# A change to a kernel

A Trainium2 kernel in raw Bass. Each change is traced through the code before it is run; then its result is given, and at the end why.

## The inputs

The reference program's inputs, by name, type and shape:

~~~text
x: float32 [8, 128, 256]
fside_S2_0: float32 [128]
ctx_2048: float32 [8, 128, 256]
mask_SxS2_bc0: bool [128, 128]
mask_BxS2_bk0: bool [8, 128]
L0_attn_Wq: float32 [256, 256]
L0_attn_Wk: float32 [256, 256]
L0_attn_Wv: float32 [256, 256]
L0_attn_Wo: float32 [256, 256]
L0_attn_bo: float32 [256]
L0_xattn_k: float32 [16, 256]
L0_ffn_shared_w1: float32 [2, 256, 176]
L0_ffn_shared_b1: float32 [2, 176]
L0_ffn_shared_w2: float32 [2, 176, 256]
L0_ffn_shared_b2: float32 [2, 256]
L0_ffn_routed_w1: float32 [16, 256, 176]
L0_ffn_routed_b1: float32 [16, 176]
L0_ffn_routed_w2: float32 [16, 176, 256]
L0_ffn_routed_b2: float32 [16, 256]
L0_ffn_centroids: float32 [16, 256]
L0_ffn_bias: float32 [16]
L1_attn_Wq: float32 [256, 256]
L1_attn_bq: float32 [256]
L1_attn_Wk: float32 [256, 256]
L1_attn_bk: float32 [256]
L1_attn_Wv: float32 [256, 256]
L1_attn_bv: float32 [256]
L1_attn_Wo: float32 [256, 256]
L1_attn_bo: float32 [256]
L1_xattn_Wq: float32 [256, 256]
L1_xattn_bq: float32 [256]
L1_xattn_Wk: float32 [64, 256]
L1_xattn_bk: float32 [64]
L1_xattn_Wv: float32 [64, 256]
L1_xattn_bv: float32 [64]
L1_xattn_Wo: float32 [256, 256]
L1_xattn_bo: float32 [256]
L1_ffn_router_w: float32 [32, 256]
L1_ffn_e_bias: float32 [32]
L1_ffn_W_gate: float32 [32, 256, 128]
L1_ffn_W_up: float32 [32, 256, 128]
L1_ffn_W_down: float32 [32, 128, 256]
L1_ffn_shared_gate: float32 [256, 256]
L1_ffn_shared_up: float32 [256, 256]
L1_ffn_shared_down: float32 [256, 256]
~~~

## The kernel

This version passes the check below. Parts that the changes do not touch are left out, as marked.

~~~python
from contextlib import ExitStack
import concourse.bass as bass
from concourse import mybir
from concourse.alu_op_type import AluOpType as ALU
ACT = mybir.ActivationFunctionType
AX = mybir.AxisListType
F32 = mybir.dt.float32
BF16 = mybir.dt.bfloat16
F16 = mybir.dt.float16
U8 = mybir.dt.uint8
U16 = mybir.dt.uint16
P = 128
B = 8
D = 256
DC = D // P
T = B * P
EPS = 1e-5
NEG = -1.0e30
FAR = -3.0e38
HF = 512
NH = T // HF
CH, CI = 16, 8
# ... lines 23 to 25 left out
NB0 = -(-F0 // P)
LAST0 = F0 - (NB0 - 1) * P
GROUP = 32
E1, I1, NG1, TKG, K1 = 32, 128, 8, 3, 4
CAP = -(-5 * T // (4 * E1))
SLOTS = E1 * CAP
SC = SLOTS // P
# ... lines 33 to 39 stand in the diff
    with ctx:
        def sb(name, shape, dt=F32):
            return ctx.enter_context(nc.sbuf_tensor(name, shape, dt))
        sems = {}
        def S(name):
            if name not in sems:
                sems[name] = ctx.enter_context(nc.semaphore(name))
            return sems[name]
        X = sb("X", [P, B, D])
        xn = sb("xn", [P, B, D])
# ... lines 50 to 56 stand in the diff
        identh = sb("identh", [P, P], F16)
        causal = sb("causal", [P, P], BF16)
        chgroup = sb("chgroup", [P, P])
        before = sb("before", [P, P], BF16)
        onesb = sb("onesb", [P, P], BF16)
        slot_iota = sb("slot_iota", [P, CAP])
        bbc = sb("bbc", [P, 5, D])
        small = sb("small", [P, NSMALL])
        skip = small[:, 0:1]
        bcol = small[:, 1:13].rearrange("p (a w) -> p a w", a=3)
        bias0 = small[:, 13:29]
        ebias = small[:, 29:61]
# ... lines 69 to 74 stand in the diff
        veps = sb("veps", [P, B])
# ... lines 76 to 82 stand in the diff
        W1 = R1[:, 0:DC * F0].rearrange("p (c f) -> p c f", c=DC)
        W2 = R1[:, DC * F0:DC * F0 + NB0 * D].rearrange("p (k d) -> p k d", k=NB0)
        EW = R1[:, 0:WRING * 3 * D].rearrange("p (e w) -> p e w", e=WRING)
        R2 = sb("R2", [P, 16384])
        pair = R2[:, 0:4096].bitcast(F16).rearrange("p (s c t) -> p s c t", s=4, c=DC)
        PTm = R2[:, 0:4096].rearrange("p (n h q) -> p n h q", n=4, h=8)
# ... lines 89 to 104 stand in the diff
        ub = R2[:, 6144:8192].rearrange("p (b d) -> p b d", b=B)
        wb = R2[:, 12288:14336].rearrange("p (b d) -> p b d", b=B)
        hid = R2[:, 0:1024].rearrange("p (n t) -> p n t", n=2)
        hg = R2[:, 1024:2048].rearrange("p (n t) -> p n t", n=2)
# ... lines 109 to 112 left out
        sel = wr0[:, 0:F0 // 2].bitcast(BF16)
# ... lines 114 to 146 left out
        VP = sb("VP", [P, 4096])
        VS = VP[:, :].rearrange("p (b h e) -> p b h e", b=B, h=16)
# ... lines 149 to 170 left out
        EW16 = [two_experts(t_) for t_ in (
# ... lines 172 to 175 left out
            wr0,
            PT[:, :, :].rearrange("p a k -> p (a k)"))]
        PS = ctx.enter_context(nc.psum_tensor("PS", [P, 8, 512], F32))
        def bank(i, n=512, parts=P):
            return PS[0:parts, i, 0:n]
# ... lines 181 to 202 stand in the diff
                return [(4 * (4 * gh + j) + 2 * rp + k, 32 * (2 * rp + k), 24, 4 * gh + j)
                        for k in range(2) for j in range(4)]
            return [(8 * (u % 2) + 2 * j + k, 64 * k, 48, 4 * (u % 2) + j) for k in range(2) for j in range(4)]
        def mask_of(c, b):
            return xmask[:, b, :] if c is CROSS else causal[:, :]
        def kv_head(c, h):
            return h // 4 if c["n"] == "ax" else h
# ... lines 210 to 252 stand in the diff
            load(b2cat[:, :], A["b2"], "b_e0")
            load(m8[:, :], A["masks"], "b_ax")
# ... lines 255 to 270 stand in the diff
            sp.wait_ge(S("stored"), 16 * B)
        @block.gpsimd
        def _(pool):
            chain = [0]
            def link(ins):
                chain[0] += 1
                ins.then_inc(S("pool_chain"), 1)
                pool.wait_ge(S("pool_chain"), chain[0])
# ... lines 279 to 297 left out
                g.tensor_tensor(X[:, b, :], X[:, b, :], bbc[:, c["ob"], :], ALU.add).then_inc(S("x_biased"), 1)
            def spreads(c, stage, then=None):
                upb = c["upb"]
                U = upb * B
# ... lines 302 to 311 left out
                            g.tensor_tensor(c["LM"][:, t % 3, 4 * k:4 * k + 4, :],
                                            mx[:, t % 4, 4 * k:4 * k + 4].unsqueeze(2).broadcast_to([P, 4, P]),
                                            mask_of(c, t // upb).unsqueeze(1).broadcast_to([P, 4, P]),
                                            ALU.subtract).then_inc(S("att_lm"), 1)
# ... lines 316 to 327 left out
            g.tensor_scalar(negidb[:, :], ident[:, :], -1.0, None, ALU.mult).then_inc(S("const"), 1)
# ... lines 329 to 331 left out
            g.tensor_copy(identh[:, :], ident[:, :]).then_inc(S("const"), 1)
            band(chgroup, chgroup[:, :].rearrange("p (a i) -> p a i", a=CH), 0, CI - 1,
                 [[-CI, CH], [0, CI]]).then_inc(S("const"), 1)
            link(g.memset(onesb[:, :], 1.0))
            g.affine_select(out=before[:, :], in_=onesb[:, :], compare_op=ALU.is_ge, fill=0.0, base=-1,
                            pattern=[[1, P]], channel_multiplier=-1).then_inc(S("const"), 1)
            g.iota(slot_iota[:, :], pattern=[[1, CAP]], base=-1000, channel_multiplier=0,
                   allow_small_or_imprecise_dtypes=True).then_inc(S("const"), 1)
            for b in range(B):
# ... lines 341 to 347 stand in the diff
                for m in range(DC):
                    v = xnT[:, m, :].rearrange("p (b c) -> p b c", b=B)[:, :, h * CI:(h + 1) * CI]
                    k = ctxT[:, m, :].rearrange("p (b c) -> p b c", b=B)[:, :, h * CI:(h + 1) * CI]
                    g.tensor_tensor(kv[:, h % 2, m, :].rearrange("p (b i j) -> p b i j", b=B, i=CI),
                                    v.unsqueeze(3).broadcast_to([P, B, CI, CI]),
                                    k.unsqueeze(2).broadcast_to([P, B, CI, CI]),
                                    ALU.mult).then_inc(S("kv_ready"), 1)
# ... lines 355 to 364 left out
            for half in range(NH):
                pool.wait_ge(S("xn16_hi"), half + 1)
                ts = slice(half * HF, (half + 1) * HF)
# ... lines 368 to 389 left out
            for j in range(NH * DC):
                half, ic = divmod(j, DC)
# ... lines 392 to 400 left out
        def _(act):
            s = nc.scalar
            chain = [0]
            def link(ins):
                chain[0] += 1
                ins.then_inc(S("act_chain"), 1)
                act.wait_ge(S("act_chain"), chain[0])
            def xnt(stage, b):
# ... lines 409 to 444 stand in the diff
                        if u >= 2:
                            act.wait_ge(S("att_t1"), past(c, "t1") + u - 1)
                        w = P if cross else 2 * P
                        s.activation(nT[:, u % 2, 0:w], bank(5, w), ACT.Copy).then_inc(S("att_nT"), 1)
                    u = t - 9
                    if 0 <= u < U and u % upb == upb - 1:
                        b = u // upb
                        act.wait_ge(S("att_t2"), past(c, "t2") + b + 1)
                        if b >= 2:
                            act.wait_ge(S("att_proj"), past(c, "proj") + b - 1)
                        s.activation(attT[:, b % 2, :, :], bank(6, 256).rearrange("p (c t) -> p c t", c=DC),
                                     ACT.Copy).then_inc(S("att_attT"), 1)
# ... lines 457 to 462 stand in the diff
                        if u >= 4:
                            act.wait_ge(S("att_pv"), past(c, "pv") + u - 3)
                        for k in range(2):
                            s.activation(PTm[:, u % 4, 4 * k:4 * k + 4, :],
                                         bank(2 + (2 * u + k) % 3).rearrange("p (h q) -> p h q", h=4),
                                         ACT.Exp, scale=c["sc"]).then_inc(S("att_exp"), 1)
# ... lines 469 to 474 stand in the diff
            for half in range(NH):
                act.wait_ge(S("xnT_ready"), 2 * B + (half + 1) * B // NH)
                ts = slice(half * HF, (half + 1) * HF)
                s.activation(xn16[:, 0, :, ts], xnT[:, :, ts], ACT.Copy).then_inc(S("xn16_hi"), 1)
# ... lines 479 to 494 left out
            for i in range(NH * NB0):
# ... lines 496 to 499 left out
                act.wait_ge(S("up0_ps"), i + 1)
                if i >= 2:
# ... lines 502 to 507 stand in the diff
            s.activation(rs1, bank(2, B * E1).rearrange("p (b e) -> p b e", b=B), ACT.Sigmoid).then_inc(S("score1"), 1)
            for b in range(B):
# ... lines 510 to 550 left out
        def _(dve):
            v = nc.vector
            chain = [0]
            def link(ins):
                chain[0] += 1
                ins.then_inc(S("dve_chain"), 1)
                dve.wait_ge(S("dve_chain"), chain[0])
            def variance(b):
                link(v.bn_stats(stats[:, b, :], X[:, b, :]))
                v.bn_aggr(mv[:, b, :], stats[:, b, :]).then_inc(S("var_ready"), 1)
            def add_to_x(b, src):
                x = X[:, b, :]
                v.tensor_tensor(x, x, src, ALU.add).then_inc(S("x_updated"), 1)
            def update(b, stage, src):
                add_to_x(b, src)
                if stage < 5:
                    dve.wait_ge(S("x_updated"), stage * B + b + 1)
                    variance(b)
            def normalise(stage, b):
# ... lines 570 to 621 stand in the diff
                        dve.wait_ge(S("att_t1"), past(c, "t1") + u + 1)
                        r = rec[:, u % 2, :]
                        if cross:
# ... lines 625 to 627 left out
                            to = att[:, b % 2, gh * P:(gh + 1) * P].rearrange("p (j r k d) -> p j r k d", j=4, r=2, k=2)[:, :, rp]
                        else:
                            o = bank(7, 2 * P).rearrange("p (k j e) -> p j k e", j=4, k=2)
                            r = r.rearrange("p (j k) -> p j k", j=4)
                            to = att[:, b % 2, u % 2 * P:(u % 2 + 1) * P].rearrange("p (j k d) -> p j k d", j=4, k=2)
# ... lines 633 to 644 left out
                    if t < U:
                        dve.wait_ge(S("att_s"), past(c, "s") + t + 1)
                        if t >= 4:
                            dve.wait_ge(S("att_lm"), past(c, "lm") + 2 * (t - 3))
# ... lines 649 to 651 left out
                    if done:
                        dve.wait_ge(S("x_updated"), stage * B + b + 1)
                        variance(b)
# ... lines 655 to 662 stand in the diff
                                       ALU.mult).then_inc(S("ub"), 1)
            for b in range(B):
                dve.wait_ge(S("skip_ps"), b + 1)
                v.tensor_tensor(wb[:, b, :], CT[:, b, :], bank(4 + b % 2, 256), ALU.mult).then_inc(S("wb_ready"), 1)
# ... lines 667 to 710 left out
            for i in range(NH * NB0):
# ... lines 712 to 725 left out
                if i % NB0 == NB0 - 1:
                    half = i // NB0
                    dve.wait_ge(S("down0"), i + 1)
                    for t in range(4):
                        b = 4 * half + t
                        dve.wait_ge(S("x_flat"), b + 1)
# ... lines 732 to 737 stand in the diff
            link(v.memset(mk1[:, :, E1:36], NEG))
            dve.wait_ge(S("score1"), 1)
            link(v.tensor_tensor(sb1, rs1, ebias[:, :].unsqueeze(1).broadcast_to([P, B, E1]), ALU.add))
# ... lines 741 to 839 left out
        def _(pe):
            PRODUCTS = ((0, 0), (0, 1), (1, 0))
            def mm(o_, l, r, start, stop):
                return nc.tensor.matmul(o_, l, r, start=start, stop=stop)
# ... lines 844 to 846 left out
            def keep_busy(n):
                w = ident[:, :].bitcast(BF16)
                for _ in range(n):
                    mm(bank(7, 256), w[:, 0:P], w, True, True)
            def xnt(stage, b):
                i = stage * B + b
                pe.wait_ge(S("ln_done"), i + 1)
                if b >= 2:
                    pe.wait_ge(S("xnT_ready"), i - 1)
# ... lines 856 to 891 stand in the diff
                            pe.wait_ge(S("att_mx"), past(c, "mx") + 2 * u + k - 1)
                        mm(bank(k), identb[:, :], m_.unsqueeze(1).broadcast_to([P, 4, P]), True, False)
                def scores(u):
                    ts = slice(u // upb * P, (u // upb + 1) * P)
                    for j in range(4):
                        for k in range(2):
                            _, row, rows, idx = unit_heads(c, u)[4 * k + j]
# ... lines 899 to 910 left out
                def scores_by_key(u):
                    ts = slice(u // upb * P, (u // upb + 1) * P)
                    for j in range(4):
                        for k in range(2):
                            _, row, rows, idx = unit_heads(c, u)[4 * k + j]
                            ins = mm(PS[:, 2 + (2 * u + k) % 3, j * P:(j + 1) * P], c["KS"][row:row + rows, idx, ts],
                                     QS[row:row + rows, idx, ts], False, j == 3)
                    ins.then_inc(S("att_st"), 1)
                def pv(u):
                    b = u // upb
                    pe.wait_ge(S("att_exp"), past(c, "exp") + 2 * u + 2)
                    for k in range(2):
# ... lines 923 to 943 stand in the diff
                    if 0 <= t - 2 < U:
                        less_max(t - 2)
                        scores_by_key(t - 2)
                    if 5 <= t < U + 5:
                        pe.wait_ge(S("att_nT"), past(c, "nT") + t - 4)
                    if turned_x:
                        pe.wait_ge(S("xnT_ready"), (stage + 1) * B + turned_x)
# ... lines 951 to 974 left out
                    if 0 <= u < U and u % upb == upb - 1:
                        b = u // upb
                        pe.wait_ge(S("att_attT"), past(c, "attT") + min((t - 7) // upb, B))
                        if projected:
                            pe.wait_ge(S("x_updated"), stage * B + projected)
                        for cc in range(DC):
# ... lines 981 to 990 stand in the diff
                if b >= 2:
                    pe.wait_ge(S("wb_ready"), b - 1)
                mm(bank(4 + b % 2, 256), chgroup[:, :], ub[:, b, :], True, True).then_inc(S("skip_ps"), 1)
            pe.wait_ge(S("toe_loaded"), 16)
# ... lines 995 to 1030 left out
            def up(i):
                half, blk = divmod(i, NB0)
                m = P if blk < NB0 - 1 else LAST0
                ts = slice(half * HF, (half + 1) * HF)
# ... lines 1035 to 1045 left out
            def down(i):
                half, blk = divmod(i, NB0)
# ... lines 1048 to 1061 left out
            up(0)
            up(1)
            for i in range(n0):
# ... lines 1065 to 1070 stand in the diff
            for b in range(B):
                for dc in range(DC):
                    ins = mm(PS[:, 2, b * E1:(b + 1) * E1], xnT[:, dc, b * P:(b + 1) * P], rwT[:, dc, :], dc == 0, dc == 1)
            ins.then_inc(S("score1_ps"), 1)
            WT = WTs[1]
            pe.wait_ge(S("w_s1"), 16)
            for j in range(NH * DC):
                half, ic = divmod(j, DC)
                ts = slice(half * HF, (half + 1) * HF)
# ... lines 1080 to 1176 left out
def lay_out(a):
    import numpy as np
    def wt(*ws):
# ... lines 1180 to 1183 left out
    def by_rows(w):
        return w.T.reshape(DC, P, -1).transpose(1, 0, 2)
    def attn(n):
        return wt(a[f"{n}_Wq"], a[f"{n}_Wk"], a[f"{n}_Wv"], a[f"{n}_Wo"])
    small = np.zeros((P, NSMALL), np.float32)
# ... lines 1189 to 1194 left out
    small[:, 29:61] = a["L1_ffn_e_bias"]
    small[:, 61:93] = by_rows(a["L0_ffn_centroids"]).reshape(P, DC * NR)
    small[:, 93:157] = by_rows(a["L1_ffn_router_w"]).reshape(P, DC * E1)
# ... lines 1198 to 1203 stand in the diff
    rows[:, 2] = a["L1_attn_bo"]
    rows[:, 3, 0:64] = a["L1_xattn_bv"]
    rows[:, 4] = a["L1_xattn_bo"]
    toe = np.zeros((P, CH, D), np.float32)
# ... lines 1208 to 1214 left out
    sel = np.zeros((3, GROUP, F0), np.uint16)
# ... lines 1216 to 1219 left out
    return dict(
        x=a["x"].transpose(1, 0, 2), ctx=a["ctx_2048"].transpose(1, 0, 2),
        ctxT=a["ctx_2048"].reshape(T, DC, P).transpose(2, 1, 0),
# ... lines 1223 to 1226 left out
        small=small, rows=rows, toe=toe, sel=sel.reshape(3 * GROUP, F0),
# ... lines 1228 to 1230 left out
        experts=np.concatenate([gate, up, a["L1_ffn_W_down"].transpose(1, 0, 2)], axis=2))
# ... lines 1232 to 1246 left out
~~~

## The check

Each version is built for the chip and then run in the instruction-level simulator with its race detector on. The run must end, and the outputs must be finite and agree with the reference within bounds. A version can fail by a data race, a semaphore race, a deadlock, NaN or inf, wrong values, a read of memory that it has not written, or a refusal by the build. The simulator fills memory that was never written with NaN and refuses most reads of bytes that still belong to an earlier tile.

## Change 1, to the kernel above

~~~diff
--- before.py
+++ after.py
@@ -33,7 +33,7 @@
 SCALE1 = 2.5
 ESPAN = [(0, 11), (11, 22), (22, 32)]
 WRING = 16
-NSMALL = 157 + NB0
+NSMALL = 157 + NB0 + 2 * DC * 64
 NMASK = B * P + P
 def decoder_kernel(nc, A, out):
     ctx = ExitStack()
@@ -50,7 +50,8 @@
         xnT = sb("xnT", [P, DC, T])
         CT = sb("CT", [P, B, D])
         ctxT = sb("ctxT", [P, DC, T])
-        wr0 = sb("wr0", [P, 2048])
+        wr0 = sb("wr0", [P, 2064])
+        VX = sb("VX", [P, B, 64])
         WTs = [sb(f"WT{i}", [P, 4, DC, D]) for i in range(2)]
         ident = sb("ident", [P, P])
         identb = sb("identb", [P, P], BF16)
@@ -69,6 +70,7 @@
         cenT = small[:, 61:93].rearrange("p (c e) -> p c e", c=DC)
         rwT = small[:, 93:157].rearrange("p (c e) -> p c e", c=DC)
         b1col = small[:, 157:157 + NB0]
+        wkv = small[:, 157 + NB0:].rearrange("p (w c e) -> p w c e", w=2, c=DC)
         stats = sb("stats", [P, B, 6])
         mv = sb("mv", [P, B, 2])
         rstd = sb("rstd", [P, B])
@@ -76,7 +78,6 @@
         mhalf = sb("mhalf", [P, 1])
         mx = sb("mx", [P, 4, 8], BF16)
         rec = sb("rec", [P, 2, 8])
-        nT = sb("nT", [P, 2, 2 * P])
         negidb = sb("negidb", [P, P], BF16)
         b2cat = sb("b2cat", [NE0, D])
         R1 = sb("R1", [P, DC * F0 + NB0 * D])
@@ -89,16 +90,20 @@
         QS = R2[:, 4096:8192].bitcast(F16).rearrange("p (g t) -> p g t", g=8)
         KSa = R1[:, 4096:8192].bitcast(F16).rearrange("p (g t) -> p g t", g=8)
         KSb = R2[:, 8192:12288].bitcast(F16).rearrange("p (g t) -> p g t", g=8)
-        VC = R2[:, 12288:12288 + B * 272].rearrange("p (b w) -> p b w", b=B)
+        KSx = R1[:, 8192:12288].bitcast(F16).rearrange("p (g t) -> p g t", g=8)
+        kx = R1[0:64, 0:1024].bitcast(F16).rearrange("p (s t) -> p s t", s=2)
+        qx = CT[:, :, :].rearrange("p b d -> p (b d)").bitcast(F16).rearrange("p (s c t) -> p s c t", s=2, c=DC)
+        VCz = wr0[:, 0:2064]
+        VC = VCz[:, 16:2064].rearrange("p (b h e) -> p b h e", b=B, h=8)
         Toe = R2[:, 8192:12288].rearrange("p (h l) -> p h l", h=CH)
         xmask = R2[:, 14464:14464 + B * P // 2].bitcast(BF16).rearrange("p (b k) -> p b k", b=B)
         att = R2[:, 14976:14976 + 2 * D].rearrange("p (n d) -> p n d", n=2)
         attT = R2[:, 15488:15488 + 2 * D].rearrange("p (n c t) -> p n c t", n=2, c=DC)
         m8 = R2[:, 16000:16000 + NMASK // 4].bitcast(U8)
+        nT = R2[:, 13824:14336].rearrange("p (n q) -> p n q", n=2)
         mk8 = m8[:, 0:B * P].rearrange("p (b k) -> p b k", b=B)
         mq8 = m8[:, B * P:B * P + P]
         LMs = R2[:, 12288:13824].bitcast(BF16).rearrange("p (n h k) -> p n h k", n=3, h=8)
-        LMx = wr0[:, 0:1536].bitcast(BF16).rearrange("p (n h k) -> p n h k", n=3, h=8)
         kv = R2[:, 0:2048].rearrange("p (n c t) -> p n c t", n=2, c=DC)
         zb = R2[:, 2048:4096].rearrange("p (n t) -> p n t", n=4)
         oT = R2[:, 4096:6144].rearrange("p (c t) -> p c t", c=DC)
@@ -181,22 +186,16 @@
         qk_scr = [nc.dram_tensor(f"qk_scr{i}", (4, D, T), F16, kind="Internal").ap() for i in range(3)]
         SELF0 = dict(n="a0", LM=LMs, H=16, dv=16, upb=2, wt=0, sc=0.25, qb=0, vb=None, ob=0, KS=KSa)
         SELF1 = dict(n="a1", LM=LMs, H=16, dv=16, upb=2, wt=1, sc=0.25, qb=1, vb=1, ob=2, KS=KSb)
-        CROSS = dict(n="ax", LM=LMx, H=32, dv=8, upb=4, wt=0, sc=float(8.0 ** -0.5), qb=2, vb=3, ob=4, KS=KSb)
+        CROSS = dict(n="ax", LM=LMs, H=32, dv=8, upb=4, wt=0, sc=float(8.0 ** -0.5), qb=2, vb=3, ob=4, KS=KSx)
         ATTENTIONS = [SELF0, SELF1, CROSS]
         def past(c, event):
             total = 0
             for a in ATTENTIONS[:ATTENTIONS.index(c)]:
                 units = a["upb"] * B
-                total += {"qk_ps": jobs(a), "qk_hi": jobs(a), "qk": jobs(a),
-                          "stacked": 16 * 12 * (2 if a is CROSS else 1), "parked": 16 * 4,
+                total += {"qk_ps": 2 * 4, "qk_hi": 2 * 4, "qk": 2 * 4, "stacked": 16 * 12 * 2, "parked": 16 * 4,
                           "s": units, "st": units, "pv": units, "nT": units, "t1": units, "att": units,
                           "lm": 2 * units, "mx": 2 * units, "exp": 2 * units}.get(event, B)
             return total
-        def jobs(c):
-            return NH * (3 if c is CROSS else 4)
-        def job_list(c):
-            one = [(0, 0), (0, 1), (1, 0)] + ([] if c is CROSS else [(1, 1)])
-            return [(half, w, cc) for half in range(NH) for w, cc in one]
         def unit_heads(c, u):
             if c is CROSS:
                 gh, rp = divmod(u % 4, 2)
@@ -210,43 +209,52 @@
         def turned(stage, b):
             if stage in (1, 4, 5):
                 return PS[:, 5, 256:512]
-            return bank({0: 0, 2: 4, 3: 0}[stage] + b % 2, 256)
+            return bank((2 if stage == 3 and b < 4 else {0: 6, 2: 4, 3: 6}[stage]) + b % 2, 256)
         GE = 4
         NGR = E1 // GE
         GS = GE * CAP
         block = ctx.enter_context(nc.Block())
         @block.sync
         def _(sp):
-            tot = {}
             def load(dst, src, sem, **kw):
-                tot[sem] = tot.get(sem, 0) + 16
                 sp.dma_start(dst, src, **kw).then_inc(S(sem), 16)
             for b in range(B):
                 load(X[:, b, :], A["x"][:, b, :], f"x_loaded{b}")
-            load(Toe[:, :, :], A["toe"], "toe_loaded")
-            load(CT[:, :, :], A["ctx"], "ctx_loaded")
-            load(ctxT[:, :, :], A["ctxT"], "ctx_loaded")
-            load(sel[0:96, :].bitcast(U16), A["sel"], "sel_ready")
-            load(WTs[1][:, :, :, :], A["wt_a1"], "w_a1")
-            def stack(c):
-                scr = qk_scr[ATTENTIONS.index(c)]
+            load(ctxT[:, :, :], A["ctxT"], "ctxT_loaded")
+            def stack_rows(scr, to, parts, c, half, sem):
                 dv = c["dv"]
                 tiles = 4 if c is CROSS else 2
                 pitch = P // tiles
+                ts = slice(half * HF, (half + 1) * HF)
+                for tile in range(tiles):
+                    for term, part in enumerate(parts):
+                        row = pitch * tile + dv * term
+                        if to is KSx:
+                            src = scr[part, 0:64, ts].rearrange("(g d) t -> d g t", g=8)
+                        else:
+                            src = scr[part, :, ts].rearrange("(g s d) t -> s d g t", g=8, s=tiles)[tile]
+                        sp.dma_start(to[row:row + dv, :, ts], src).then_inc(S(sem), 16)
+            def stack(c):
+                scr = qk_scr[ATTENTIONS.index(c)]
                 for half in range(NH):
                     ts = slice(half * HF, (half + 1) * HF)
+                    sp.wait_ge(S("att_qk_hi"), past(c, "qk_hi") + 4 * (half + 1))
+                    sp.wait_ge(S("att_qk"), past(c, "qk") + 4 * (half + 1))
+                    for part in range(4):
+                        sp.dma_start(scr[part, :, ts].rearrange("(c p) t -> p c t", p=P),
+                                     pair[:, part, :, ts]).then_inc(S(f"att_parked{half}"), 16)
                     sp.wait_ge(S(f"att_parked{half}"), past(c, "parked") + 64)
-                    for tile in range(tiles):
-                        for w, parts in ((0, (0, 0, 1)), (1, (2, 3, 2))):
-                            for term, part in enumerate(parts):
-                                row = pitch * tile + dv * term
-                                if w == 1 and c is CROSS:
-                                    src = scr[part, 0:64, ts].rearrange("(g d) t -> d g t", g=8)
-                                else:
-                                    src = scr[part, :, ts].rearrange("(g s d) t -> s d g t", g=8, s=tiles)[tile]
-                                dst = (QS, c["KS"])[w]
-                                sp.dma_start(dst[row:row + dv, :, ts], src).then_inc(S(f"att_stacked{half}"), 16)
+                    stack_rows(scr, QS, (0, 0, 1), c, half, f"att_stacked{half}")
+                    stack_rows(scr, c["KS"], (2, 3, 2), c, half, f"att_stacked{half}")
             stack(SELF0)
+            load(Toe[:, :, :], A["toe"], "toe_loaded")
+            load(CT[:, :, :], A["ctx"], "ctx_loaded")
+            load(sel[0:96, :].bitcast(U16), A["sel"], "sel_ready")
+            load(WTs[1][:, :, :, :], A["wt_a1"], "w_a1")
+            sp.wait_ge(S("kx_lo"), NH)
+            for part in range(2):
+                sp.dma_start(qk_scr[2][2 + part, 0:64, :], kx[:, part, :]).then_inc(S("kx_parked"), 16)
+            sp.wait_ge(S("kx_parked"), 32)
             sp.wait_ge(S("att_st"), 2 * B)
             load(W1[:, :, :], A["w1"], "w_e0")
             load(W2[:, :, :], A["w2"], "w_e0")
@@ -255,16 +263,33 @@
             sp.wait_ge(S("att_proj"), B)
             load(WTs[0][:, :, :, :], A["wt_ax"], "w_ax")
             stack(SELF1)
+            sp.wait_ge(S("w16_hi"), 2 * NH * NB0)
+            sp.wait_ge(S("w16_lo"), 2 * NH * NB0)
+            for half in range(NH):
+                stack_rows(qk_scr[2], KSx, (2, 3, 2), CROSS, half, f"kx_stacked{half}")
+            def expert(e):
+                sl = e % WRING
+                load(EW[:, sl, :], A["experts"][:, e, :], f"ew{sl // GE}")
+            for e in range(10):
+                expert(e)
+            for half in range(NH):
+                ts = slice(half * HF, (half + 1) * HF)
+                sp.wait_ge(S("qx_hi"), 2 * (half + 1))
+                sp.wait_ge(S("qx_lo"), 2 * (half + 1))
+                for part in range(2):
+                    sp.dma_start(qk_scr[2][part, :, ts].rearrange("(c p) t -> p c t", p=P),
+                                 qx[:, part, :, ts]).then_inc(S(f"qx_parked{half}"), 16)
+                sp.wait_ge(S(f"qx_parked{half}"), 32)
+                sp.wait_ge(S("att_st"), past(CROSS, "st") - B * (1 - half))
+                stack_rows(qk_scr[2], QS, (0, 0, 1), CROSS, half, f"qx_stacked{half}")
             sp.wait_ge(S("att_proj"), 2 * B)
             load(WTs[1][:, :, :, :], A["wt_s1"], "w_s1")
-            for e in range(E1):
-                if e == WRING:
-                    stack(CROSS)
+            sp.wait_ge(S("att_st"), past(CROSS, "st") + 4 * B)
+            for e in range(10, E1):
                 if e >= WRING and e % GE == 0:
                     sp.wait_ge(S("cwA_lo"), (e - WRING) // GE + 1)
                     sp.wait_ge(S("cwB_lo"), (e - WRING) // GE + 1)
-                sl = e % WRING
-                load(EW[:, sl, :], A["experts"][:, e, :], f"ew{sl // GE}")
+                expert(e)
             for b in range(B):
                 sp.wait_ge(S("x_updated"), 5 * B + b + 1)
                 sp.dma_start(out[:, b, :], X[:, b, :]).then_inc(S("stored"), 16)
@@ -341,7 +366,7 @@
                 add_row(SELF0, 0, b)
             spreads(SELF0, 0)
             pool.wait_ge(S("xnT_ready"), 2 * B)
-            pool.wait_ge(S("ctx_loaded"), 32)
+            pool.wait_ge(S("ctxT_loaded"), 16)
             for h in range(CH):
                 if h >= 2:
                     pool.wait_ge(S("conv_done"), 2 * (h - 1))
@@ -409,36 +434,33 @@
                 act.wait_ge(S("xnT_ps"), stage * B + b + 1)
                 s.activation(xnT[:, :, b * P:(b + 1) * P], turned(stage, b).rearrange("p (c t) -> p c t", c=DC),
                              ACT.Copy).then_inc(S("xnT_ready"), 1)
-            def park(c, half):
-                scr = qk_scr[ATTENTIONS.index(c)]
-                ts = slice(half * HF, (half + 1) * HF)
-                act.wait_ge(S("att_qk_hi"), past(c, "qk_hi") + (half + 1) * jobs(c) // NH)
-                act.wait_ge(S("att_qk"), past(c, "qk") + (half + 1) * jobs(c) // NH)
-                for part in range(4):
-                    if c is CROSS and part >= 2:
-                        act.dma_start(scr[part, 0:64, ts], pair[0:64, part, 0, ts]).then_inc(S(f"att_parked{half}"), 16)
-                    else:
-                        act.dma_start(scr[part, :, ts].rearrange("(c p) t -> p c t", p=P),
-                                      pair[:, part, :, ts]).then_inc(S(f"att_parked{half}"), 16)
+            def prepare(c, stage):
+                act.wait_ge(S("small"), 16)
+                i = 0
+                for half in range(NH):
+                    for b in range(4 * half, 4 * half + 4):
+                        xnt(stage, b)
+                    for w in range(2):
+                        for cc in range(DC):
+                            i += 1
+                            act.wait_ge(S("att_qk_ps"), past(c, "qk_ps") + i)
+                            s.activation(pair[:, 2 * w, cc, half * HF:(half + 1) * HF], bank(2 * w + cc), ACT.Identity,
+                                         bias=bcol[:, c["qb"], 2 * w + cc:2 * w + cc + 1]).then_inc(S("att_qk_hi"), 1)
+            def cross_keys():
+                for half in range(NH):
+                    act.wait_ge(S("kx_ps"), half + 1)
+                    s.activation(kx[:, 0, half * HF:(half + 1) * HF], bank(half, parts=64), ACT.Identity,
+                                 bias=bcol[0:64, 2, 2:3]).then_inc(S("kx_hi"), 1)
+            def cross_queries(half):
+                for cc in range(DC):
+                    act.wait_ge(S("qx_ps"), DC * half + cc + 1)
+                    s.activation(qx[:, 0, cc, half * HF:(half + 1) * HF], bank(2 * half + cc), ACT.Identity,
+                                 bias=bcol[:, 2, cc:cc + 1]).then_inc(S("qx_hi"), 1)
             def attention(c, stage):
                 n, H, dv, upb = c["n"], c["H"], c["dv"], c["upb"]
                 cross = n == "ax"
-                if not cross:
-                    for b in range(B):
-                        xnt(stage, b)
-                act.wait_ge(S("small"), 16)
-                for i, (half, w, cc) in enumerate(job_list(c)):
-                    m = 64 if cross and w else P
-                    act.wait_ge(S("att_qk_ps"), past(c, "qk_ps") + i + 1)
-                    s.activation(pair[0:m, 2 * w, cc, half * HF:(half + 1) * HF], bank(i % 4, parts=m), ACT.Identity,
-                                 bias=bcol[0:m, c["qb"], 2 * w + cc:2 * w + cc + 1]).then_inc(S("att_qk_hi"), 1)
-                    if i == jobs(c) // NH:
-                        park(c, 0)
-                park(c, 1)
                 U = upb * B
-                for half in range(NH):
-                    act.wait_ge(S(f"att_parked{half}"), past(c, "parked") + 64)
-                for t in range(U + 16):
+                for t in range(U + 17):
                     u = t - 5
                     if 0 <= u < U:
                         act.wait_ge(S("att_pv"), past(c, "pv") + u + 1)
@@ -457,6 +479,8 @@
                     u = t - 15
                     if 0 <= u < U and u % upb == upb - 1:
                         xnt(stage + 1, u // upb)
+                    if c is SELF1 and t in (U // 2 + 16, U + 16):
+                        cross_queries((t - 16) // U)
                     u = t - 2
                     if 0 <= u < U:
                         act.wait_ge(S("att_st"), past(c, "st") + u + 1)
@@ -469,6 +493,8 @@
             act.dma_start(WTs[0][:, :, :, :], A["wt_a0"]).then_inc(S("w_a0"), 16)
             act.dma_start(small[:, :], A["small"]).then_inc(S("small"), 16)
             act.dma_start(bbc[:, :, :], A["rows"]).then_inc(S("rows"), 16)
+            prepare(SELF0, 0)
+            cross_keys()
             attention(SELF0, 0)
             for b in range(B):
                 xnt(2, b)
@@ -502,6 +528,7 @@
                     act.wait_ge(S("hg"), i - 1)
                 s.activation(hid[0:m, i % 2, :], bank(i % 2, parts=m), ACT.Relu,
                              bias=b1col[0:m, blk:blk + 1]).then_inc(S("hid"), 1)
+            prepare(SELF1, 3)
             attention(SELF1, 3)
             attention(CROSS, 4)
             act.wait_ge(S("score1_ps"), 1)
@@ -570,52 +597,74 @@
                 dve.wait_ge(S("rstd"), stage * B + b + 1)
                 v.tensor_scalar(xn[:, b, :], X[:, b, :], mv[:, b, 0:1], rstd[:, b:b + 1], ALU.subtract,
                                 ALU.mult).then_inc(S("ln_done"), 1)
-            for b in range(B):
+            for b in range(6):
                 dve.wait_ge(S(f"x_loaded{b}"), 16)
                 variance(b)
-            for b in range(B):
+            for b in range(4):
                 normalise(0, b)
+            for b in range(6, B):
+                dve.wait_ge(S(f"x_loaded{b}"), 16)
+                variance(b)
+            for b in range(4, B):
+                normalise(0, b)
+            def prepare(c):
+                dv = c["dv"]
+                if c is SELF0:
+                    v.memset(VS[:, :, :, dv:2 * dv], 1.0)
+                dve.wait_ge(S("rows"), 16)
+                dve.wait_ge(S("small"), 16)
+                i = 0
+                for half in range(NH):
+                    ts = slice(half * HF, (half + 1) * HF)
+                    for w in range(2):
+                        for cc in range(DC):
+                            i += 1
+                            dve.wait_ge(S("att_qk_hi"), past(c, "qk_hi") + i)
+                            v.scalar_tensor_tensor(pair[:, 2 * w + 1, cc, ts], bank(2 * w + cc),
+                                                   bcol[:, c["qb"], 2 * w + cc:2 * w + cc + 1],
+                                                   pair[:, 2 * w, cc, ts], ALU.add, ALU.subtract).then_inc(S("att_qk"), 1)
+                    for b in range(4 * half, 4 * half + 4):
+                        dve.wait_ge(S("att_v_ps"), past(c, "v_ps") + b + 1)
+                        to = VS[:, b, :, 0:dv]
+                        of = bank(4 + b % 2, D).rearrange("p (h e) -> p h e", h=16)
+                        if c["vb"] is None:
+                            v.tensor_copy(to, of).then_inc(S("att_v"), 1)
+                        else:
+                            v.tensor_tensor(to, of, bbc[:, c["vb"], :].rearrange("p (h e) -> p h e", h=16),
+                                            ALU.add).then_inc(S("att_v"), 1)
+            def cross_keys():
+                for half in range(NH):
+                    ts = slice(half * HF, (half + 1) * HF)
+                    dve.wait_ge(S("kx_hi"), half + 1)
+                    v.scalar_tensor_tensor(kx[:, 1, ts], bank(half, parts=64), bcol[0:64, 2, 2:3], kx[:, 0, ts],
+                                           ALU.add, ALU.subtract).then_inc(S("kx_lo"), 1)
+                dve.wait_ge(S("vx_ps"), 1)
+                v.tensor_tensor(VX[:, :, :], bank(2).rearrange("p (b e) -> p b e", b=B),
+                                bbc[:, 3, 0:64].unsqueeze(1).broadcast_to([P, B, 64]), ALU.add).then_inc(S("vx"), 1)
+            def cross_values():
+                link(v.memset(VCz, 0.0))
+                v.memset(VC[:, :, :, 8:16], 1.0).then_inc(S("vc"), 1)
+                dve.wait_ge(S("vx"), 1)
+                v.tensor_copy(VC[:, :, :, 0:8], VX[:, :, :].rearrange("p b (h e) -> p b h e", h=8)).then_inc(S("vc"), 1)
+                dve.wait_ge(S("b_ax"), 16)
+                link(v.tensor_tensor(xmask[:, :, :], mk8[:, :, :],
+                                     mq8[:, :].unsqueeze(1).broadcast_to([P, B, P]), ALU.max))
+                v.tensor_scalar(xmask[:, :, :], xmask[:, :, :], NEG, None, ALU.mult).then_inc(S("xmask"), 1)
+            def cross_queries(half):
+                for cc in range(DC):
+                    dve.wait_ge(S("qx_hi"), DC * half + cc + 1)
+                    v.scalar_tensor_tensor(qx[:, 1, cc, half * HF:(half + 1) * HF], bank(2 * half + cc),
+                                           bcol[:, 2, cc:cc + 1], qx[:, 0, cc, half * HF:(half + 1) * HF],
+                                           ALU.add, ALU.subtract).then_inc(S("qx_lo"), 1)
             def attention(c, stage):
                 n, H, dv, upb = c["n"], c["H"], c["dv"], c["upb"]
                 cross = n == "ax"
-                if c is SELF0:
-                    v.memset(VS[:, :, :, dv:2 * dv], 1.0)
-                if cross:
-                    link(v.memset(VC, 0.0))
-                    v.memset(VC[:, :, 16:272].rearrange("p b (h e) -> p b h e", h=8)[:, :, :, 8:16], 1.0)
-                dve.wait_ge(S("rows"), 16)
-                dve.wait_ge(S("small"), 16)
-                if cross:
-                    dve.wait_ge(S("b_ax"), 16)
-                    link(v.tensor_tensor(xmask[:, :, :], mk8[:, :, :],
-                                         mq8[:, :].unsqueeze(1).broadcast_to([P, B, P]), ALU.max))
-                    v.tensor_scalar(xmask[:, :, :], xmask[:, :, :], NEG, None, ALU.mult).then_inc(S("xmask"), 1)
-                for i, (half, w, cc) in enumerate(job_list(c)):
-                    m = 64 if cross and w else P
-                    ts = slice(half * HF, (half + 1) * HF)
-                    dve.wait_ge(S("att_qk_hi"), past(c, "qk_hi") + i + 1)
-                    v.scalar_tensor_tensor(pair[0:m, 2 * w + 1, cc, ts], bank(i % 4, parts=m),
-                                           bcol[0:m, c["qb"], 2 * w + cc:2 * w + cc + 1],
-                                           pair[0:m, 2 * w, cc, ts], ALU.add, ALU.subtract).then_inc(S("att_qk"), 1)
-                nkv = 8 if cross else 16
-                for b in range(B):
-                    dve.wait_ge(S("att_v_ps"), past(c, "v_ps") + b + 1)
-                    if cross:
-                        to = VC[:, b, 16:272].rearrange("p (h e) -> p h e", h=8)[:, :, 0:dv]
-                    else:
-                        to = VS[:, b, :, 0:dv]
-                    of = bank(4 + b % 2, nkv * dv).rearrange("p (h e) -> p h e", h=nkv)
-                    if c["vb"] is None:
-                        v.tensor_copy(to, of).then_inc(S("att_v"), 1)
-                    else:
-                        v.tensor_tensor(to, of, bbc[:, c["vb"], 0:nkv * dv].rearrange("p (h e) -> p h e", h=nkv),
-                                        ALU.add).then_inc(S("att_v"), 1)
                 U = upb * B
                 if cross:
                     dve.wait_ge(S("xmask"), 1)
                 else:
                     dve.wait_ge(S("const"), 4)
-                for t in range(U + 14):
+                for t in range(U + 17):
                     u = t - 7
                     if 0 <= u < U:
                         b = u // upb
@@ -655,8 +704,12 @@
                     u = t - 13
                     if 0 <= u < U and u % upb == upb - 1:
                         normalise(stage + 1, u // upb)
+                    if c is SELF1 and t in (U // 2 + 16, U + 16):
+                        cross_queries((t - 16) // U)
+            prepare(SELF0)
+            cross_keys()
             attention(SELF0, 0)
-            dve.wait_ge(S("ctx_loaded"), 32)
+            dve.wait_ge(S("ctx_loaded"), 16)
             dve.wait_ge(S("ln_done"), 2 * B)
             for b in range(B):
                 v.scalar_tensor_tensor(ub[:, b, :], xn[:, b, :], skip[:, 0:1], CT[:, b, :], ALU.mult,
@@ -732,6 +785,8 @@
                         update(b, 2, bank(4 + t, 256))
             for b in range(4, B):
                 normalise(3, b)
+            prepare(SELF1)
+            cross_values()
             attention(SELF1, 3)
             attention(CROSS, 4)
             v.memset(gs1[:, :, NG1:13], NEG)
@@ -856,36 +911,71 @@
                 for cc in range(DC):
                     ins = tr(turned(stage, b)[:, cc * P:(cc + 1) * P], xn[:, b, cc * P:(cc + 1) * P])
                 ins.then_inc(S("xnT_ps"), 1)
+            def prepare(c, stage):
+                WT = WTs[c["wt"]]
+                if stage == 3:
+                    pe.wait_ge(S("hid"), NH * NB0)
+                    pe.wait_ge(S("hg"), NH * NB0)
+                i = 0
+                for half in range(NH):
+                    if stage == 3 and half:
+                        pe.wait_ge(S("x_updated"), 3 * B)
+                    for b in range(4 * half, 4 * half + 4):
+                        xnt(stage, b)
+                    if half == 0:
+                        pe.wait_ge(S(f"w_{c['n']}"), 16)
+                    pe.wait_ge(S("xnT_ready"), stage * B + 4 * half + 4)
+                    for w in range(2):
+                        for cc in range(DC):
+                            i += 1
+                            if half:
+                                pe.wait_ge(S("att_qk"), past(c, "qk") + i - 4)
+                            for dc in range(DC):
+                                ins = mm(bank(2 * w + cc), WT[:, w, dc, cc * P:(cc + 1) * P],
+                                         xnT[:, dc, half * HF:(half + 1) * HF], dc == 0, dc == 1)
+                            ins.then_inc(S("att_qk_ps"), 1)
+                    if stage == 3 and half == 0:
+                        pe.wait_ge(S("x_updated"), 3 * B)
+                    for b in range(4 * half, 4 * half + 4):
+                        if b >= 2:
+                            pe.wait_ge(S("att_v"), past(c, "v") + b - 1)
+                        for dc in range(DC):
+                            ins = mm(bank(4 + b % 2, D), xnT[:, dc, b * P:(b + 1) * P], WT[:, 2, dc, :], dc == 0, dc == 1)
+                        ins.then_inc(S("att_v_ps"), 1)
+            def cross_keys():
+                pe.wait_ge(S("ctxT_loaded"), 16)
+                pe.wait_ge(S("small"), 16)
+                for half in range(NH):
+                    pe.wait_ge(S("att_qk"), 4 + half + 1)
+                    for dc in range(DC):
+                        ins = mm(bank(half, parts=64), wkv[:, 0, dc, :], ctxT[:, dc, half * HF:(half + 1) * HF], dc == 0, dc == 1)
+                    ins.then_inc(S("kx_ps"), 1)
+                pe.wait_ge(S("att_qk"), 7)
+                for b in range(B):
+                    for dc in range(DC):
+                        ins = mm(PS[:, 2, b * 64:(b + 1) * 64], ctxT[:, dc, b * P:(b + 1) * P], wkv[:, 1, dc, :], dc == 0, dc == 1)
+                ins.then_inc(S("vx_ps"), 1)
+            def cross_queries(half):
+                pe.wait_ge(S("w_ax"), 16)
+                pe.wait_ge(S("xnT_ready"), 4 * B + 4 * (half + 1))
+                for cc in range(DC):
+                    for dc in range(DC):
+                        ins = mm(bank(2 * half + cc), WTs[0][:, 0, dc, cc * P:(cc + 1) * P],
+                                 xnT[:, dc, half * HF:(half + 1) * HF], dc == 0, dc == 1)
+                    ins.then_inc(S("qx_ps"), 1)
             def attention(c, stage):
                 n, H, dv, upb = c["n"], c["H"], c["dv"], c["upb"]
                 cross = n == "ax"
                 WT = WTs[c["wt"]]
-                if not cross:
-                    for b in range(B):
-                        xnt(stage, b)
-                pe.wait_ge(S(f"w_{n}"), 16)
-                src = ctxT if cross else xnT
-                pe.wait_ge(S("xnT_ready"), stage * B + B)
-                for i, (half, w, cc) in enumerate(job_list(c)):
-                    m = 64 if cross and w else P
-                    if i >= 4:
-                        pe.wait_ge(S("att_qk"), past(c, "qk") + i - 3)
-                    for dc in range(DC):
-                        ins = mm(bank(i % 4, parts=m), WT[:, w, dc, cc * P:cc * P + m],
-                                 (src if w else xnT)[:, dc, half * HF:(half + 1) * HF], dc == 0, dc == 1)
-                    ins.then_inc(S("att_qk_ps"), 1)
-                for b in range(B):
-                    if b >= 2:
-                        pe.wait_ge(S("att_v"), past(c, "v") + b - 1)
-                    w = 64 if cross else D
-                    for dc in range(DC):
-                        ins = mm(bank(4 + b % 2, w), src[:, dc, b * P:(b + 1) * P], WT[:, 2, dc, 0:w], dc == 0, dc == 1)
-                    ins.then_inc(S("att_v_ps"), 1)
-                per_half = 384 if cross else 192
                 def mask(u):
                     b = u // upb
                     if u % (upb * B // NH) == 0:
-                        pe.wait_ge(S(f"att_stacked{u // (upb * B // NH)}"), past(c, "stacked") + per_half)
+                        half = u // (upb * B // NH)
+                        if cross:
+                            pe.wait_ge(S(f"kx_stacked{half}"), 16 * 12)
+                            pe.wait_ge(S(f"qx_stacked{half}"), 16 * 12)
+                        else:
+                            pe.wait_ge(S(f"att_stacked{half}"), past(c, "stacked") + 16 * 12 * 2)
                     m_ = mask_of(c, b)
                     for k in range(2):
                         if u >= 1:
@@ -923,21 +1013,27 @@
                         for j in range(4):
                             h = unit_heads(c, u)[4 * k + j][0]
                             if cross:
-                                w = 16 + 32 * kv_head(c, h) - 16 * k
-                                ins = mm(PS[32 * j:32 * j + 32, 5, 0:P], VC[:, b, w:w + 32],
+                                w = 256 * b + 16 + 32 * kv_head(c, h) - 16 * k
+                                ins = mm(PS[32 * j:32 * j + 32, 5, 0:P], VCz[:, w:w + 32],
                                          PTm[:, u % 4, 4 * k + j, :], k == 0, k == 1)
                             else:
                                 ins = mm(PS[32 * j:32 * j + 32, 5, k * P:(k + 1) * P], VS[:, b, h, :],
                                          PTm[:, u % 4, 4 * k + j, :], True, True)
                     ins.then_inc(S("att_pv"), 1)
                 U = upb * B
-                pe.wait_ge(S("att_v"), past(c, "v") + B)
-                pe.wait_ge(S("const"), 5)
-                keep_busy(140 if cross else 60)
                 if cross:
                     pe.wait_ge(S("xmask"), 1)
+                    pe.wait_ge(S("vc"), 2)
+                    pe.wait_ge(S("qx_lo"), 4)
+                else:
+                    pe.wait_ge(S("att_v"), past(c, "v") + B)
+                    pe.wait_ge(S("att_qk"), past(c, "qk") + 8)
+                pe.wait_ge(S("const"), 5)
+                if c is SELF0:
+                    pe.wait_ge(S("kx_lo"), NH)
+                    pe.wait_ge(S("vx"), 1)
                 projected = turned_x = 0
-                for t in range(U + 15):
+                for t in range(U + 16):
                     if t < U:
                         mask(t)
                         scores(t)
@@ -981,10 +1077,13 @@
                             ins = mm(PS[:, 6, 256:512], attT[:, b % 2, cc, :], WT[:, 3, cc, :], cc == 0, cc == 1)
                         ins.then_inc(S("att_proj"), 1)
                         projected += 1
+                    if c is SELF1 and t in (U // 2 + 15, U + 15):
+                        cross_queries((t - 15) // U)
             pe.wait_ge(S("const"), 1)
             keep_busy(32)
+            prepare(SELF0, 0)
+            cross_keys()
             attention(SELF0, 0)
-            pe.wait_ge(S("ctx_loaded"), 32)
             pe.wait_ge(S("const"), 6)
             for b in range(B):
                 pe.wait_ge(S("ub"), b + 1)
@@ -1065,6 +1164,7 @@
                 if i + 2 < n0:
                     up(i + 2)
                 down(i)
+            prepare(SELF1, 3)
             attention(SELF1, 3)
             attention(CROSS, 4)
             pe.wait_ge(S("xnT_ready"), 6 * B)
@@ -1198,6 +1298,7 @@
     b1 = np.zeros(NB0 * P, np.float32)
     b1[0:F0] = np.concatenate([a["L0_ffn_shared_b1"].ravel(), a["L0_ffn_routed_b1"].ravel()])
     small[:, 157:157 + NB0] = b1.reshape(NB0, P).T
+    small[:, 157 + NB0:] = np.stack([by_rows(a["L1_xattn_Wk"]), by_rows(a["L1_xattn_Wv"])], axis=1).reshape(P, -1)
     rows = np.zeros((P, 5, D), np.float32)
     rows[:, 0] = a["L0_attn_bo"]
     rows[:, 1] = a["L1_attn_bv"]
~~~

### Trace

1. The diff, hunk by hunk.
 - Constants: `NSMALL` grows by 256 columns.
 - Buffers: `wr0` goes to 2064 columns, `VX` is new, `wkv` views `small`, `nT` moves to `R2[:, 13824:14336]`. `KSx` is `R1[:, 8192:12288]`, `kx` is `R1[0:64, 0:1024]`, `qx` lies over `CT`, and `VC` lies in `wr0`; `LMx` goes.
 - `past` becomes fixed counts; `jobs` and `job_list` go; `turned` uses banks 6/7 (2/3 for stage 3, b < 4).
 - SP: parks `pair` itself, stacks, parks `kx` and `qx`, and reorders the loads.
 - Pool: waits on `ctxT_loaded`.
 - ACT: `park` and two `att_parked` waits go; `prepare`, `cross_keys` and `cross_queries` come in.
 - DVE and PE: the same split, plus `cross_values`; `keep_busy` in attention goes.
 - `lay_out`: fills `wkv`.

2. Space. `VX` adds 2048 B per partition, `small` 1024 B and `wr0` 64 B, while `nT` frees 2048 B. The growth is 1088 B and the total cannot be formed from the printed lines.

3. `VCz` indices. 2048 / (8·8) gives e = 32: 8 values, 8 ones, 16 zeros. `w = 256 * b + 16 + 32 * kv_head(c, h) - 16 * k` has a minimum of 0 and ends at most at 1792 + 16 + 224 + 32 = 2064. With k = 1 the slice begins in the previous head's zeros, or in the 16 zeroed columns at the front. Reads stay in bounds, and `link(v.memset(VCz, 0.0))` writes every column first. `two_experts(wr0)` is left out, so its handling of the 2064 columns is not seen.

4. PSUM in `prepare`, stage 0. Jobs i = 1..4 use banks 0..3; i = 5 waits `att_qk` ≥ 1 and i = 8 waits ≥ 4, so each bank is free of both readers (`att_qk` i follows `att_qk_hi` i). V uses banks 4/5 behind `att_v` ≥ b − 1. Transposes use banks 6/7; b = 4 waits `xnT_ready` ≥ 3, which covers b = 2. `cross_keys` writes banks 0, 1 and 2 after `att_qk` 5, 6 and 7. Each of the eight `vx` groups in bank 2 closes before the next starts.

5. `prepare` at stage 3. DVE's updates read `bank(4 + t, 256)`, banks 4..7. Do b = 4 (bank 6) or V (banks 4/5) collide with them? Both `half` arms have `pe.wait_ge(S("x_updated"), 3 * B)`, which is 24, the count after stages 0, 1 and 2. Transposes 0..3 use banks 2/3, after `hid` and `hg` reach `NH * NB0`. Which bank `hg` reads is in lines left out.

6. `cross_queries`. For SELF1, U = 16. PE acts at t = 23 and 31 (range 32), ACT and DVE at 24 and 32 (range 33); `(t - 15) // U` gives 0 and 1. Half 0 waits `xnT_ready` ≥ 36, and ACT's `xnt(4, 3)` is at t = 22. Score banks 0..3 are out of use, since t ≥ 16 starts no new `scores` and the last exp precedes the last `pv`. `qx` overwrites `CT`, whose last printed reader is DVE's `wb` multiply in an earlier stage, ordered through PE's waits on later DVE increments such as SELF1's `att_qk`.

7. R1. `kx` (columns 0:1024) is parked and awaited (`kx_parked` 32) before `W1` loads. `KSx` loads after `w16_hi` and `w16_lo`. Experts 0..9 end at column 7680, below 8192; expert 10 (7680:8448) waits `att_st` ≥ past + 32, the last reader of `KSx`. For QS, half 0 waits 32 − 8 = 24, the end of SELF1's first eight units. These close.

8. Deadlock. SP waits for SELF0's `att_qk` and then `kx_lo`. PE needs `w_a0` and `small` (loaded on ACT) and `ctxT`, loaded before `stack`. Nothing before `kx_lo` needs `toe`, `ctx` or `w_a1`. CROSS needs `w_ax`, loaded after `att_proj` 8. No cycle appears.

9. The waits that left with removed blocks. The old ACT `attention` ran, before its loop, `act.wait_ge(S(f"att_parked{half}"), past(c, "parked") + 64)` for both halves. The bytes it guarded: `pair` is `R2[:, 0:4096]` as F16 (s, c, t), and `PTm` is the same 4096 columns. ACT writes `PTm[:, u % 4, 4 * k:4 * k + 4, :]` in the exp step. Does something else now put the parking DMAs' reads before that write?

10. For u = 0, k = 0, exp writes columns 0:512. `pair[:, 0, 0, 512:1024]`, which the half-1 parking DMA reads, is F16 512..1023, so fp32 columns 256:512. They overlap. Exp waits `att_st` ≥ past + 1 only; its `att_pv` wait begins at u = 4. `att_st` comes from `scores_by_key(0)` on PE. `mask(0)` has `u // 8 == 0` and waits `att_stacked0` ≥ past + 384. In SP's `stack`, half 0 is parked, awaited and stacked; only then does half 1 wait `att_qk` 8 and issue its parks on `att_parked1`. So `att_stacked0` proves that half 0 is parked and says nothing of half 1.

11. Other paths. PE's entry waits `att_qk` ≥ 8, which is DVE's writing of `pair`, not the DMA's reading; `kx_lo` and `vx` concern other bytes. `att_stacked1` is awaited first at `mask(8)`, after exp of units 0, 1 and beyond is free to run. SP's wait on `att_parked1` orders only SP. Queue order does not help: the parks are issued after half 0's stacks, and the Trainium skill says a DMA's completion is not FIFO per issuing engine and only its full semaphore count tells that it has landed. Some lines of `scores` are left out, but nothing printed there carries `att_parked1`.

12. The read of `pair` half 1 by DMA and the write of `PTm` by ACT are therefore unordered, first in SELF0 and again in SELF1. In time the park probably ends before exp begins, since a unit of scores, maxima and LM lies between; values may well be right. A detector that asks for an order still reports it.

13. Forecast. The banks, indices, counts and R1 reuse hold on the printed lines. The one fault found is the lost `att_parked1` wait, met at the first exp of SELF0, before any value could be wrong. The expected failure is a data race in SBUF; a pass would need the detector to accept it or an unseen wait.

Verdict before the run: it fails with a data race (chance of passing: 17 in 100).

### Result

The version deadlocked.

~~~text
DeadlockException: Deadlock detected!
simulate(): machine quiescent with 64 timeline(s) still parked — deadlock:
  core 0 I-108: parked on SemWait { wait: SyncWait { sync_type: semaphore, id: 121, ant_name: Some("att_st"), wait_mode: sem_ge_imm, wait_value: Some(16), wait_reg: None }, receive_overhead_ns: 0 }
  core 0 I-1136: parked on SemWait { wait: SyncWait { sync_type: semaphore, id: 121, ant_name: Some("att_st"), wait_mode: sem_ge_imm, wait_value: Some(1), wait_reg: None }, receive_overhead_ns: 8 }
  core 0 I-2273: parked on SemWait { wait: SyncWait { sync_type: semaphore, id: 212, ant_name: Some("att_s"), wait_mode: sem_ge_imm, wait_value: Some(1), wait_reg: None }, receive_overhead_ns: 7 }
[cut]
~~~

## Trying a fix

The message parks `att_st` >= 16 (likely SP, before the `W1` load), `att_st` >= 1 (ACT, first exp) and `att_s` >= 1 (DVE, t = 0); the rest is cut. All need PE's unit 0, behind `mask(0)`, which waits `att_stacked0` >= 0 + 384. SELF0 issues 2 calls of `stack_rows`, each 2 tiles x 3 parts: 12 DMAs, 192. The change replaced `per_half`, 192 for self-attention, by the old CROSS count, and `past` charges the same 384. CROSS now has its own semaphores with 16 * 12, which is right. Both counts must be 192, or SELF1 starves too. Steps 9 to 12 also stand: ACT's exp needs the removed `att_parked` waits, for SELF0 and SELF1, because `att_stacked0` does not cover half 1; they return at ACT's loop, before the writes to `PTm`.

~~~diff
--- before.py
+++ after.py
@@ -193,5 +193,5 @@
             for a in ATTENTIONS[:ATTENTIONS.index(c)]:
                 units = a["upb"] * B
-                total += {"qk_ps": 2 * 4, "qk_hi": 2 * 4, "qk": 2 * 4, "stacked": 16 * 12 * 2, "parked": 16 * 4,
+                total += {"qk_ps": 2 * 4, "qk_hi": 2 * 4, "qk": 2 * 4, "stacked": 16 * 12, "parked": 16 * 4,
                           "s": units, "st": units, "pv": units, "nT": units, "t1": units, "att": units,
                           "lm": 2 * units, "mx": 2 * units, "exp": 2 * units}.get(event, B)
@@ -461,4 +461,7 @@
                 cross = n == "ax"
                 U = upb * B
+                if not cross:
+                    for half in range(NH):
+                        act.wait_ge(S(f"att_parked{half}"), past(c, "parked") + 64)
                 for t in range(U + 17):
                     u = t - 5
@@ -976,5 +979,5 @@
                             pe.wait_ge(S(f"qx_stacked{half}"), 16 * 12)
                         else:
-                            pe.wait_ge(S(f"att_stacked{half}"), past(c, "stacked") + 16 * 12 * 2)
+                            pe.wait_ge(S(f"att_stacked{half}"), past(c, "stacked") + 16 * 12)
                     m_ = mask_of(c, b)
                     for k in range(2):
~~~

The waits become 192 for SELF0 and 384 for SELF1, exactly what SP's DMAs supply per half. The ACT waits ask for 64 and 128 parks, whose inputs come from `prepare`, already issued, so they add no cycle and order the exp writes after both parks. No space changes. What remains is everything past SELF0's first unit, which has never run: the reuse of `wr0`, `R1`, `CT` and banks 0 to 3 beside left-out lines. Chance of passing: 77 in 100.

The patched version passed the check.

The run confirms that the counts are reachable and nothing later fails; it was not run on a chip. The patch cures the deadlock. No run tested ACT's new waits alone. The one on `att_parked0` adds no order, since `att_stacked0` already implies it; the other puts the first exps after half 1's parks, whose source bytes they overwrite. The forecast's "64 and 128 parks" are semaphore counts: 4 and 8 parks per half.

## Why change 1 failed

A `wait_ge` above the total of all reachable increments never passes; the code's own loops give that total. Before the change, `per_half` and the factor `(2 if a is CROSS else 1)` kept the two kinds of attention apart. A chip would hang too: the hang-debugging page of the Trainium skill lists unsatisfiable semaphore waits as a cause.

The trace in hindsight. Step 10 took the 384 in `mask(0)` as reachable without multiplying out the DMAs. Step 8 looked only for a cycle in the order of loads and waits and left out this semaphore, so its "No cycle appears" did not rule out a hang, and step 13's claim that the counts hold was false. The removed lines gave the answer: `per_half = 384 if cross else 192` and `16 * 12 * (2 if a is CROSS else 1)`.

The race of steps 9 to 12 is a real gap on the printed lines, but no run reached it: ACT stopped before its first exp. The patched version puts the waits back, so its pass does not show whether the detector would have reported the race.

To carry over. When a change regroups DMAs under a semaphore, recount the increments from the loops for each caller and compare them with every wait constant and the running offset, before ruling out a hang by tracing order alone.
